# A change to a kernel

A Trainium2 kernel in raw Bass. Each change is traced through the code before it is run; then its result is given, and at the end why.

## The inputs

From the reference program:

~~~python
kernel_name = 'mk_decoder_postln_d1_seqx_r8_eb2bc0'
~~~

The reference program's inputs, by name, type and shape:

~~~text
x: float32 [2, 256, 512]
ctx_4096: float32 [2, 512, 512]
L0_attn_w_attn: float32 [512, 1536]
L0_attn_b_attn: float32 [1536]
L0_attn_w_proj: float32 [512, 512]
L0_attn_b_proj: float32 [512]
L0_xattn_Wq: float32 [512, 4096]
L0_xattn_Wk: float32 [512, 1024]
L0_xattn_Wv: float32 [512, 1024]
L0_xattn_Wo: float32 [4096, 512]
L0_xattn_q_norm_w: float32 [128]
L0_xattn_k_norm_w: float32 [128]
L0_ffn_up: float32 [16, 32, 128]
L0_ffn_down: float32 [16, 128, 32]
L0_ffn_perm: int32 [512]
~~~

## The kernel

This version passes the check below. Parts that the changes do not touch are left out, as marked.

~~~python
from contextlib import ExitStack
import concourse.bass as bass
from concourse import mybir
P = 128
ALU = mybir.AluOpType
ACT = mybir.ActivationFunctionType
AX = mybir.AxisListType
F32 = mybir.dt.float32
F32R = mybir.dt.float32r
I32 = mybir.dt.int32
B, S, D = 2, 256, 512
TOK = B * S
TT = TOK // P
# ... lines 14 to 17 left out
SA_HEADS, SA_DIM = 32, 16
SA_SCALE = 1.0 / SA_DIM
SLOPES = [2.0 ** (-(h + 1) / 4) for h in range(SA_HEADS)]
MASKED = -1e36
XH, KVH, HD = 32, 8, 128
GRP = XH // KVH
KEYS = C + S
KTL = KEYS // P
HALF = KEYS // 2
X_SCALE = float(HD) ** -0.5
RMS_EPS = 1e-6
FH, FD, FM = 16, 32, 128
HPT = P // FD
def three_passes(nc, out, a_hi, a_lo, b_hi, b_lo, first, last):
    nc.tensor.matmul(out, a_hi, b_hi, start=first, stop=False)
    nc.tensor.matmul(out, a_hi, b_lo, start=False, stop=False)
# ... lines 34 to 41 left out
    def sem(self, name):
        return self.ctx.enter_context(self.nc.semaphore(name))
HB = SA_HEADS * B
PER_TILE = P // SA_DIM
# ... lines 46 to 49 left out
def order_of_work():
    order = [("S", 0)]
    q, skipped = 0, set()
    for n in range(HB):
        if n + 1 < HB:
            order.append(("S", n + 1))
        if q not in skipped and (q % PARTS == 2 or q % (2 * PARTS) == PARTS + 4):
            skipped.add(q)
# ... lines 58 to 74 left out
    for q in range(q, ROWS * PARTS + 5):
# ... lines 76 to 78 left out
        order += [("Q", j) for j in range(TT) if q == ROWS * PARTS + (-1, 1, 4, 4)[j]]
# ... lines 80 to 87 left out
def self_attention_and_keys(nc, d, k):
    with ExitStack() as ctx:
# ... lines 90 to 99 left out
        v, att = k.q_sq, k.q
# ... lines 101 to 109 left out
        bias = t.sb("alibi", [P, 2, S])
        s_sb = t.sb("s_self", [P, 2, 3 * P])
        pT = t.sb("pT_self", [P, 2, 3 * P])
        mx = t.sb("mx_self", [P, 2, 2])
        nm = t.sb("nm_self", [P, 2, 2])
# ... lines 115 to 123 left out
        k_raw = t.sb("k_raw", [P, KVH, HD])
        k_sq = t.sb("k_sq", [P, KVH // 2, HD])
# ... lines 126 to 128 left out
        k_nrm = t.sb("k_nrm", [P, KVH, HD])
        kT_st = t.sb("kT_st", [P, 2, KVH, P])
        v_st = t.sb("v_st", [P, 2, KVH, HD])
        x, bank, ident = k.x, k.bank, k.ident
# ... lines 133 to 140 left out
        qk_ps, q_out, k_out = t.sem("qk_ps"), t.sem("q_out"), t.sem("k_out")
        v_ps, v_out = t.sem("v_ps"), t.sem("v_out")
        bias_made = t.sem("alibi_made")
        s_ps, s_half, s_out = t.sem("s_ps_self"), t.sem("s_half_self"), t.sem("s_out_self")
        nm_made, p_made = t.sem("nm_made_self"), t.sem("p_made_self")
        pt_ps, pt_out, o_ps = t.sem("pt_ps_self"), t.sem("pt_out_self"), t.sem("o_ps_self")
        rinv_made, att_out = t.sem("rinv_made_self"), t.sem("att_out")
        at_ps, at_hi, at_lo = t.sem("at_ps_self"), t.sem("at_hi_self"), t.sem("at_lo_self")
        y_ps, y_sum, y_stats, y_mv = t.sem("y_ps1"), t.sem("y_sum1"), t.sem("y_stats1"), t.sem("y_mv1")
        var_made, rstd_made, x1_made = t.sem("var_made1"), t.sem("rstd_made1"), t.sem("x1_made")
        x1t_ps, x1t_hi, x1t_lo = t.sem("x1t_ps"), t.sem("x1t_hi"), t.sem("x1t_lo")
        c_in = [t.sem("c_in0"), t.sem("c_in1")]
        ct_ps, ct_hi, ct_lo = t.sem("ct_ps"), t.sem("ct_hi"), t.sem("ct_lo")
        g_ps = t.sem("group_ps")
        kg_out, ksq_made, kss_made, kms_made = t.sem("kg_out"), t.sem("ksq_made"), t.sem("kss_made"), t.sem("kms_made")
# ... lines 156 to 164 stand in the diff
        ORDER = order_of_work()
        pairs = [(h, b) for h in range(SA_HEADS) for b in range(B)]
        GH = KVH // 2
        def tokens(j):
            return slice(j * P, (j + 1) * P)
        def split_of(p, i):
            return (w_hi[:, SLOT[p], i, :], w_lo[:, SLOT[p], i, :]) if p < 7 else (k.wq_hi[:, i, :], k.wq_lo[:, i, :])
        @block.sync
        def _(sp):
            def load_weights(p):
                name, g = (("w_attn", 0), ("w_attn", 1), ("w_attn", 2), ("Wk", 0), ("Wk", 1), ("Wv", 0), ("Wv", 1),
                           ("w_proj", 0), ("Wq", 0))[p]
                for i in range(KT):
                    split = KT * (p - 1) + i + 1
                    if p > 0 and split <= EARLY:
# ... lines 180 to 201 left out
            v_view = k.v_dram.rearrange("h p (n e) -> p h n e", e=HD)
            k_view = k.kT_dram.rearrange("h p (n e) -> p h n e", e=P)
            for n in range(ROWS):
                at = n % 2 * KTL + n // 2
# ... lines 206 to 212 left out
                sp.dma_start(v_view[:, :, at, :], v_st[:, n % 2, :, :]).then_inc(v_store[n % 2], 16)
                sp.wait_ge(kt_out, 2 * n + 2)
                sp.dma_start(k_view[:, :, at, :], kT_st[:, n % 2, :, :]).then_inc(k_store[n % 2], 16)
# ... lines 216 to 220 left out
        def _(pool):
# ... lines 222 to 236 left out
            def alibi(h):
                if h >= 2:
                    pool.wait_ge(s_out, 2 * (h - 1))
                nc.gpsimd.tensor_scalar(bias[:, h % 2, :], rel[:], SLOPES[h] / SA_SCALE, 1.0, ALU.mult, ALU.mult)\
# ... lines 241 to 259 left out
        def _(act):
# ... lines 261 to 267 left out
            def exponentials(n):
                h, b = pairs[n]
                act.wait_ge(nm_made, n + 1)
                for qt, (a, e) in enumerate(((0, P), (P, 3 * P))):
                    nc.scalar.activation(s_sb[:, n % 2, a:e], s_sb[:, n % 2, a:e], ACT.Exp,
                                         bias=nm[:, n % 2, qt:qt + 1], scale=SA_SCALE,
                                         accum_out=rsum[:, 2 * b + qt, h:h + 1]).then_inc(p_made, 1)
            def part(n, r):
                if r in (2, 4):
                    g = r // 2 - 1
                    w = slice(GH * g, GH * (g + 1))
                    if n >= 1:
# ... lines 280 to 282 left out
                        nc.scalar.activation(kT_st[:, (n - 1) % 2, w, :].rearrange("p h e -> p (h e)"),
                                             bank[:, TRANSPOSED, :], ACT.Copy, scale=nw[:]).then_inc(kt_out, 1)
# ... lines 285 to 307 left out
            for m in range(KT):
                act.wait_ge(qk_ps, m + 1)
                nc.scalar.activation(qT[:, m, :], bank[:, 4 + m, :], ACT.Identity, bias=cols[:, m:m + 1])\
# ... lines 311 to 322 left out
            for what, a in ORDER:
                if what == "S":
                    exponentials(a)
# ... lines 326 to 344 left out
                elif what == "Q":
                    act.wait_ge(q_ps, a + 1)
                    nc.scalar.activation(k.q[:, a, :], bank[:, a, :], ACT.Copy).then_inc(q_rows_out, 1)
        @block.vector
        def _(dve):
# ... lines 350 to 355 left out
            nc.vector.tensor_scalar(odd[:], even[:], -1.0, 1.0, ALU.mult, ALU.add).then_inc(mask, 1)
# ... lines 357 to 364 left out
            def softmax_shift(n):
# ... lines 366 to 368 left out
                for qt, (a, e, rel0) in enumerate(((0, P, P), (P, 3 * P, 0))):
                    nc.vector.tensor_tensor_reduce(out=s_sb[:, n % 2, a:e], in0=bank[:, n % 2, a:e],
                                                   in1=bias[:, h % 2, rel0:S], scale=1.0, scalar=-3e38,
                                                   op0=ALU.add, op1=ALU.max,
                                                   accum_out=mx[:, n % 2, qt:qt + 1])\
# ... lines 374 to 376 left out
                nc.vector.tensor_scalar(nm[:, n % 2, :], mx[:, n % 2, :], -SA_SCALE, None, ALU.mult)\
# ... lines 378 to 383 left out
            def take_attention(m):
                w = slice(PER_TILE * m, PER_TILE * (m + 1))
# ... lines 386 to 389 left out
                nc.vector.tensor_tensor(att[:, :, m * P:(m + 1) * P].rearrange("p t (h e) -> p t h e", e=SA_DIM),
                                        bank[:, 4, :].rearrange("p (t h e) -> p t h e", t=TT, e=SA_DIM),
                                        rinv[:, :, w].rearrange("p t (h a) -> p t h a", a=1)
                                        .to_broadcast([P, TT, PER_TILE, SA_DIM]), ALU.mult).then_inc(att_out, 1)
# ... lines 394 to 399 left out
            def part(n, r):
# ... lines 401 to 404 left out
                if r in (3, 5):
                    g = r // 2 - 1
                    dve.wait_ge(ksq_made, 2 * n + g + 1)
                    nc.vector.tensor_reduce(k_ss[:, GH * g:GH * (g + 1)], k_sq[:], AX.X, ALU.add).then_inc(kss_made, 1)
                if r == 5:
                    dve.wait_ge(kss_made, 2 * n + 2)
                    nc.vector.tensor_scalar(k_ms[:], k_ss[:], 1.0 / HD, RMS_EPS, ALU.mult, ALU.add).then_inc(kms_made, 1)
# ... lines 412 to 415 left out
                elif r == 7:
# ... lines 417 to 419 left out
                    nc.vector.tensor_tensor(k_nrm[:], k_raw[:], k_inv[:].rearrange("p (h a) -> p h a", a=1)
                                            .to_broadcast([P, KVH, HD]), ALU.mult).then_inc(knrm_made, 1)
# ... lines 422 to 429 left out
            nc.vector.tensor_tensor(nw[:], cols[:, 2 * KT:2 * KT + 1], cols[:, 2 * KT + 1:2 * KT + 2], ALU.mult)\
# ... lines 431 to 434 left out
            for m in range(KT):
                dve.wait_ge(qk_ps, KT + m + 1)
                for dst, keep in ((kT_even, even), (kT_odd, odd)):
                    nc.vector.tensor_scalar(dst[:, m, :], bank[:, 4 + m, :], cols[:, KT + m:KT + m + 1],
                                            keep[:], ALU.add, ALU.mult).then_inc(k_out, 1)
            context_lo(0)
            for what, a in vector_order(ORDER):
# ... lines 442 to 454 left out
                elif what == "Y":
                    done = LN_ORDER.index(a) + 1
                    dve.wait_ge(y_ps, done)
                    nc.vector.tensor_tensor(x[:, a, :], bank[:, a, :], x[:, a, :], ALU.add).then_inc(y_sum, 1)
                    dve.wait_ge(y_sum, done)
                    nc.vector.bn_stats(stats[:, a, :], x[:, a, :]).then_inc(y_stats, 1)
                    dve.wait_ge(y_stats, done)
                    nc.vector.bn_aggr(mv[:, a, :], stats[:, a, :]).then_inc(y_mv, 1)
                    dve.wait_ge(y_mv, done)
                    nc.vector.tensor_scalar(var[:, a:a + 1], mv[:, a, 1:2], LN_EPS, None, ALU.add).then_inc(var_made, 1)
                elif what == "LN":
                    dve.wait_ge(rstd_made, LN_ORDER.index(a) + 1)
                    nc.vector.tensor_scalar(x[:, a, :], x[:, a, :], mv[:, a, 0:1], rstd[:, a:a + 1],
                                            ALU.subtract, ALU.mult).then_inc(x1_made, 1)
                elif what == "XT":
                    done = LN_ORDER.index(a) + 1
                    dve.wait_ge(x1t_hi, done)
                    nc.vector.tensor_tensor(xT_lo[:, :, tokens(a)], bank[:, a, :].rearrange("p (k t) -> p k t", k=KT),
                                            f32(xT_hi[:, :, tokens(a)]), ALU.subtract).then_inc(x1t_lo, 1)
                elif what == "WQ":
                    for i in range(KT):
# ... lines 476 to 494 stand in the diff
            for j in range(TT):
                pe.wait_ge(x_in[j], 16)
                for i in range(KT):
                    last = nc.tensor.transpose(bank[:, j, tokens(i)], x[:, j, i * P:(i + 1) * P], ident[:])
                last.then_inc(xt_ps, 1)
            pe.wait_ge(xt_lo, TT)
            for m in range(2 * KT):
                if m == 1:
                    pe.wait_ge(bias_in, 64)
                    nc.tensor.transpose(bank[:, 7, 0:2 * KT + 2], col_rows[:], ident[0:2 * KT + 2, 0:2 * KT + 2])\
                        .then_inc(col_ps, 1)
                if m == 3:
                    pe.wait_ge(col_out, 1)
                if m >= KT:
                    pe.wait_ge(q_out, m - KT + 1)
# ... lines 510 to 524 left out
            def scores(n):
                h, b = pairs[n]
                m, r = h // PER_TILE, 32 * (h % PER_TILE // 2)
                keys = kT_odd if h % 2 else kT_even
                if n >= 2:
                    pe.wait_ge(s_out, n - 1)
                nc.tensor.matmul(bank[:, n % 2, 0:P], qT[r:r + 32, m, b * S:b * S + P],
                                 keys[r:r + 32, m, b * S:b * S + P], start=True, stop=True)
                nc.tensor.matmul(bank[:, n % 2, P:3 * P], qT[r:r + 32, m, b * S + P:b * S + S],
                                 keys[r:r + 32, m, b * S:b * S + S], start=True, stop=True).then_inc(s_ps, 1)
# ... lines 535 to 541 left out
            def weigh_values(n):
                h, b = pairs[n]
                w = slice(h * SA_DIM, (h + 1) * SA_DIM)
# ... lines 545 to 547 left out
                for qt, kt, start, stop in ((0, 0, True, True), (1, 0, True, False), (1, 1, False, True)):
                    at = (2 * b + qt) * P + h % PER_TILE * SA_DIM
                    last = nc.tensor.matmul(bank[:, 4, at:at + SA_DIM], pT[:, n % 2, tokens(qt + kt)],
# ... lines 551 to 599 left out
            for what, a in ORDER:
                if what == "S":
                    scores(a)
# ... lines 603 to 626 left out
                        last = nc.tensor.transpose(bank[:, a, tokens(i)], x[:, a, i * P:(i + 1) * P], ident[:])
                    last.then_inc(x1t_ps, 1)
                elif what == "Q":
                    if a == 0:
                        pe.wait_ge(x1t_lo, TT)
                        pe.wait_ge(wq_los, KT)
                    for i in range(KT):
                        last = three_passes(nc, bank[:, a, :], xT_hi[:, i, tokens(a)], xT_lo[:, i, tokens(a)],
                                            k.wq_hi[:, i, :], k.wq_lo[:, i, :], i == 0, i == KT - 1)
                    last.then_inc(q_ps, 1)
UNITS = 2 * B
UT = 4
TILES = UNITS * UT
PIECE = 4
RING = 3
FILLERS = ((("W", 2), ("QT", 2), ("QT", 3), ("W", 3)),
# ... lines 643 to 648 stand in the diff
    def __init__(self, i, first=False, more=True, ahead=True):
        self.i, self.first, self.more, self.ahead = i, first, more, ahead
        begin, shift = (self.BEFORE, 0) if first else (self.BEFORE - 2 + self.EACH * i, self.BEFORE - 2)
        shift = self.BEFORE if first else shift
        self.use, self.bank = {}, {}
        n = 0
        for s in range(UNITS):
            for what, a in self.tensor_order(s):
                if what in ("T", "Q", "QT", "W"):
                    self.use[s, what, a] = begin + n
                    self.bank[s, what, a] = 4 + (shift + n) % RING
                    n += 1
        self.end = begin + n
# ... lines 662 to 668 stand in the diff
        return kept
    def scored(self, s):
        return self.more or s < UNITS - 1
    def tensor_order(self, s):
        f = self.fillers(s)
        order = [("T", 0), ("S", 0), ("T", 1), f[0], f[1], ("T", 2), ("O", 0), ("S", 1), ("T", 3), ("O", 1),
                 ("S", 2), ("T", 4), ("O", 2), ("S", 3), ("T", 5), ("O", 3), f[2], f[3], ("O", 4), ("O", 5)]
        return [e for e in order if e is not None and (e[0] != "S" or self.scored(s))]
    def scalar_order(self, s):
        f = self.fillers(s)
        order = [("T", 0), ("T", 1), ("E", 0), f[0], f[1], ("T", 2), ("T", 3), ("E", 1), ("T", 4), ("E", 2),
                 ("T", 5), ("E", 3), f[2], f[3], ("O", 0)]
        return [e for e in order if e is not None and (e[0] != "E" or self.scored(s))]
    def vector_order(self, s):
        f = self.fillers(s)
# ... lines 684 to 687 left out
def cross_attention(nc, d, k):
    with ExitStack() as ctx:
# ... lines 690 to 697 left out
        wo_raw = t.sb("wo_raw", [P, GRP, D])
        wo_hi = t.sb("wo_hi", [P, GRP, D], F32R)
        wo_lo = t.sb("wo_lo", [P, GRP, D], F32R)
        q, q_sq, q_ss, q_ms, q_inv, q_rms, minus_half = k.q, k.q_sq, k.q_ss, k.q_ms, k.q_inv, k.q_rms, k.minus_half
        qT_hi = t.sb("qT_hi", [P, GRP, TOK], F32R)
        qT_lo = t.sb("qT_lo", [P, GRP, TOK], F32R)
        prob = t.sb("prob", [P, 2 * UT, KEYS])
        mx = t.sb("x_mx", [P, 2 * UT])
        nm = t.sb("x_nm", [P, 2 * UT])
        rsum = t.sb("x_rsum", [P, 2 * UT])
        rinv = t.sb("x_rinv", [P, 2 * UT])
        pT_hi = t.sb("pT_hi", [P, KTL, UT * P], F32R)
        pT_lo = t.sb("pT_lo", [P, KTL, UT * P], F32R)
        oT_hi = t.sb("oT_hi", [P, GRP, TOK], F32R)
        oT_lo = t.sb("oT_lo", [P, GRP, TOK], F32R)
        x, bank, ident = k.x, k.bank, k.ident
        k_in = k.k_in
        v_in = [t.sem("xv_in0"), t.sem("xv_in1")]
        wq_in, wo_in = t.sem("wq_in"), t.sem("wo_in")
        piece_hi = t.sem("piece_hi")
        k_split, v_split, wq_split, wo_split = t.sem("xk_split"), t.sem("xv_split"), t.sem("wq_split"), t.sem("wo_split")
        ring_full = t.sem("ring_full")
# ... lines 720 to 725 stand in the diff
        s_full, mx_made, nm_made = t.sem("s_full"), t.sem("x_mx_made"), t.sem("x_nm_made")
        exp_made, rinv_made, prob_made = t.sem("exp_made"), t.sem("x_rinv_made"), t.sem("prob_made")
        pt_his = t.sem("pt_his")
        o_full, o_his, o_out = t.sem("o_full"), t.sem("o_his"), t.sem("o_out")
        x_stats, x_mv, var_made, rstd_made, x2_made = (t.sem("x_stats"), t.sem("x_mv"), t.sem("x_var"), t.sem("x_rstd"),
                                                       t.sem("x2_made"))
        perm_in, index_made, perm_made, matrix_made = (t.sem("perm_in"), t.sem("index_made"), t.sem("perm_made"),
                                                       t.sem("matrix_made"))
        perm_row_i, perm_row, index_row = wq_raw[:, 0, :].bitcast(I32), wq_raw[:, 1, :], wq_raw[:, 2, :]
        perm_cols_i, perm_cols = wq_raw[:, 3, 0:KT].bitcast(I32), wq_raw[:, 3, KT:2 * KT]
        index_col = wq_raw[:, 3, 2 * KT:3 * KT]
        block = ctx.enter_context(nc.Block())
        def turns(eng, body):
            body(Turn(0, first=True))
            with eng.Fori(1, KVH - 2) as i:
                body(Turn(i))
            body(Turn(KVH - 2, ahead=False))
            body(Turn(KVH - 1, more=False, ahead=False))
        def first_bank(use):
            return 4 + use % RING
        last_use = Turn(KVH - 1, more=False, ahead=False).end
# ... lines 747 to 749 left out
        def column(u, j):
            g, tt = tile_of(u, j)
            return slice(tt * GRP + g, tt * GRP + g + 1)
        def columns(b):
            return slice(2 * b * GRP, 2 * (b + 1) * GRP)
        @block.sync
        def _(sp):
            wq_view = d["Wq"].rearrange("(k p) (h n) -> h p k n", p=P, n=D)
            wo_view = d["Wo"].rearrange("(h g p) n -> h p g n", p=HD, g=GRP)
# ... lines 759 to 804 left out
        def _(pool):
            awaited = pool.alloc_register("awaited")
            def wait_alone(sem, value):
                if not isinstance(value, int):
                    pool.reg_mov(awaited, value)
                    value = awaited
                pool.wait_ge(begun, 1)
                pool.wait_ge(sem, value)
            def split(hi, lo, raw, count, done):
                nc.gpsimd.tensor_scalar(hi, raw, 1.0, 1.0, ALU.mult, ALU.mult).then_inc(piece_hi, 1)
                pool.wait_ge(piece_hi, count + 1)
                nc.gpsimd.tensor_tensor(lo, raw, f32(hi), ALU.subtract).then_inc(done, 1)
            def keys(b, piece, i, count):
                w = slice(piece * HALF, (piece + 1) * HALF)
                wait_alone(k_in[b], 16 * i + 16)
                split(k_hi[:, b, w], k_lo[:, b, w], k_raw[b][:, w], count, k_split)
            def values(b, piece, i, count):
                w = slice(piece * HALF, (piece + 1) * HALF)
                wait_alone(v_in[b], 16 * i + 16)
                split(v_hi[:, b, w], v_lo[:, b, w], v_raw[:, b, w], count, v_split)
            def query_weights(piece, i, count):
                wait_alone(wq_in, 16 * i)
                split(wq_hi[:, piece, :], wq_lo[:, piece, :], wq_raw[:, piece, :], count, wq_split)
            def output_weights(piece, i, count):
                wait_alone(wo_in, 16 * i + 16)
                split(wo_hi[:, piece, :], wo_lo[:, piece, :], wo_raw[:, piece, :], count, wo_split)
            def inverse_rms(b, i):
                pool.wait_ge(ms_made, 2 * i + b - 1)
                nc.gpsimd.tensor_tensor(q_inv[:, columns(b)], q_ms[:, columns(b)], minus_half[:, columns(b)], ALU.pow)\
                    .then_inc(inv_made, 1)
            def norm(n, s):
# ... lines 836 to 848 stand in the diff
                i, c = turn.i, turn.pieces
                def norms(s, tiles):
                    for j in tiles:
                        norm(TILES * i + UT * (s + 1) + j, UT * ((s + 1) % 2) + j)
                norms(0, (0,))
                if not turn.first:
                    wait_alone(o_full, UNITS * i)
                values(1, 0, i, c)
# ... lines 857 to 863 stand in the diff
                output_weights(2, i, c + 4)
                norms(1, (1, 2, 3))
                output_weights(3, i, c + 5)
                if turn.more:
                    for p in range(2):
                        keys(0, p, i + 1, c + 6 + p)
                norms(2, (0,))
                if turn.more:
                    wait_alone(o_full, UNITS * i + 2)
                    values(0, 0, i + 1, c + 8)
                norms(2, (1, 2, 3))
                if turn.more:
                    inverse_rms(0, i + 1)
                    values(0, 1, i + 1, c + 9)
                    for p in range(2):
                        keys(1, p, i + 1, c + 10 + p)
                    norms(3, (0,))
                    if turn.ahead:
                        wait_alone(ring_full, turn.use[3, "Q", 3] + 1)
# ... lines 883 to 898 left out
            for i in range(KT):
                nc.gpsimd.tensor_scalar(k.gather[:, i, :], perm_row, index_col[:, i:i + 1], None, ALU.is_equal)\
                    .then_inc(matrix_made, 1)
                nc.gpsimd.tensor_scalar(k.scatter[:, i, :], index_row, perm_cols[:, i:i + 1], None, ALU.is_equal)\
                    .then_inc(matrix_made, 1)
            for i in range(TT):
                pool.wait_ge(var_made, i + 1)
                nc.gpsimd.tensor_tensor(k.rstd[:, i:i + 1], k.var[:, i:i + 1], minus_half[:, 0:1], ALU.pow)\
                    .then_inc(rstd_made, 1)
        @block.scalar
        def _(act):
            def take_queries(tt, use, at):
                act.wait_ge(ring_full, use + 1)
                nc.scalar.activation(q[:, tt, :], bank[:, at, :], ACT.Copy).then_inc(q_out, 1)
            def split_queries(tt, use, at):
# ... lines 914 to 924 stand in the diff
            act.wait_ge(k_in[0], 16)
            for p in range(2):
# ... lines 927 to 939 stand in the diff
                                .then_inc(pt_his, 1)
                        elif what == "Q":
                            take_queries(a, turn.use[s, what, a], turn.bank[s, what, a])
                        elif what == "QT":
                            split_queries(a, turn.use[s, what, a], turn.bank[s, what, a])
                        elif what == "O":
                            act.wait_ge(o_full, UNITS * i + s + 1)
                            g, rows = 2 * (s % 2), slice(s // 2 * S, (s // 2 + 1) * S)
                            nc.scalar.activation(oT_hi[:, g:g + 2, rows], bank[:, 7, :].rearrange("p (g t) -> p g t", g=2),
                                                 ACT.Copy).then_inc(o_his, 1)
            turns(act, body)
        @block.vector
        def _(dve):
            nc.vector.memset(flag[:], 0.0).then_inc(begun, 1)
            def sum_squares(tt, i, use, at):
                dve.wait_ge(q_out, TT * i + tt + 1 - TT)
                for g in range(GRP):
                    w = slice(g * HD, (g + 1) * HD)
                    nc.vector.tensor_tensor_reduce(out=q_sq[:, tt, w], in0=bank[:, at, w], in1=q[:, tt, w],
                                                   scale=1.0, scalar=0.0, op0=ALU.mult, op1=ALU.add,
                                                   accum_out=q_ss[:, tt * GRP + g:tt * GRP + g + 1])\
                        .then_inc(ring_out if g == GRP - 1 else ss_part, 1)
                if tt % 2:
                    dve.wait_ge(ss_part, (GRP - 1) * (TT * i + tt + 1 - TT))
                    dve.wait_ge(ring_out, use + 1)
                    nc.vector.tensor_scalar(q_ms[:, columns(tt // 2)], q_ss[:, columns(tt // 2)], 1.0 / HD, RMS_EPS,
                                            ALU.mult, ALU.add).then_inc(ms_made, 1)
            def query_scales(b, i):
                dve.wait_ge(inv_made, 2 * i + b - 1)
                nc.vector.tensor_scalar(q_rms[:, columns(b)], q_inv[:, columns(b)], X_SCALE, None, ALU.mult)\
                    .then_inc(rms_made, 1)
                dve.wait_ge(rms_made, 2 * i + b - 1)
            def split_queries(tt, i, at):
                dve.wait_ge(qt_his, TT * i + tt + 1)
# ... lines 974 to 983 stand in the diff
                                        ALU.mult, ALU.mult).then_inc(nm_made, 1)
            def invert_sum(n, u, j):
                s = UT * (u % 2) + j
                dve.wait_ge(exp_made, n + 1)
                nc.vector.reciprocal(rinv[:, s:s + 1], rsum[:, s:s + 1]).then_inc(rinv_made, 1)
# ... lines 989 to 994 stand in the diff
                w = slice(p * HALF, (p + 1) * HALF)
                dve.wait_ge(first_hi, p + 1)
                nc.vector.tensor_tensor(k_lo[:, 0, w], k_raw[0][:, w], f32(k_hi[:, 0, w]), ALU.subtract)\
                    .then_inc(k_split, 1)
            def statistics(i):
                nc.vector.bn_stats(k.stats[:, i, :], x[:, i, :]).then_inc(x_stats, 1)
                dve.wait_ge(x_stats, i + 1)
                nc.vector.bn_aggr(k.mv[:, 0, i, :], k.stats[:, i, :]).then_inc(x_mv, 1)
                dve.wait_ge(x_mv, i + 1)
                nc.vector.tensor_scalar(k.var[:, i:i + 1], k.mv[:, 0, i, 1:2], LN_EPS, None, ALU.add).then_inc(var_made, 1)
            def normalise(i):
                dve.wait_ge(rstd_made, i + 1)
                nc.vector.tensor_scalar(x[:, i, :], x[:, i, :], k.mv[:, 0, i, 0:1], k.rstd[:, i:i + 1],
                                        ALU.subtract, ALU.mult).then_inc(x2_made, 1)
            dve.wait_ge(first_inv, 1)
            nc.vector.tensor_scalar(q_rms[:], q_inv[:], X_SCALE, None, ALU.mult).then_inc(first_rms, 1)
# ... lines 1011 to 1017 stand in the diff
                i = turn.i
                for s in range(UNITS):
# ... lines 1020 to 1026 stand in the diff
                            dve.wait_ge(pt_his, KTL * (UNITS * i + s) + a + 1)
                            nc.vector.tensor_tensor(pT_lo[:, a, :], bank[:, turn.bank[s, what, a], :],
                                                    f32(pT_hi[:, a, :]), ALU.subtract).then_inc(ring_out, 1)
                        elif what == "Q":
                            sum_squares(a, i + 1, turn.use[s, what, a], turn.bank[s, what, a])
                        elif what == "QT":
                            split_queries(a, i if s == 0 else i + 1, turn.bank[s, what, a])
                        elif what == "W":
                            add_output(a, turn.use[s, what, a], turn.bank[s, what, a])
                        elif what == "O":
                            dve.wait_ge(o_his, UNITS * i + s + 1)
                            g, rows = 2 * (s % 2), slice(s // 2 * S, (s // 2 + 1) * S)
                            nc.vector.tensor_tensor(oT_lo[:, g:g + 2, rows],
                                                    bank[:, 7, :].rearrange("p (g t) -> p g t", g=2),
                                                    f32(oT_hi[:, g:g + 2, rows]), ALU.subtract).then_inc(o_out, 1)
                    if s == 0 and not turn.first:
                        query_scales(1, i)
                    if s == 2 and turn.more:
                        query_scales(0, i + 1)
                if not turn.more:
                    dve.wait_ge(ring_out, turn.use[3, "W", 1] + 1)
# ... lines 1048 to 1058 left out
        @block.tensor
        def _(pe):
            def ring_free(use):
                pe.wait_ge(ring_out, use - RING + 1)
            def queries(tt, use, at):
                ring_free(use)
                for m in range(KT):
                    w = slice(tt * P, (tt + 1) * P)
                    last = three_passes(nc, bank[:, at, :], k.x1_hi[:, m, w], k.x1_lo[:, m, w],
                                        wq_hi[:, m, :], wq_lo[:, m, :], m == 0, m == KT - 1)
                last.then_inc(ring_full, 1)
            def transposed_queries(tt, i, use, at, first=False):
                if not first:
                    pe.wait_ge(q_out, TT * i + tt + 1 - TT)
                if not (first and use < RING):
                    ring_free(use)
# ... lines 1075 to 1081 stand in the diff
                    pe.wait_ge(exp_made, n - 1)
# ... lines 1083 to 1089 stand in the diff
                pe.wait_ge(o_out, UNITS * i + 2 * (tt // 2) + 2)
                w = slice(tt * P, (tt + 1) * P)
                ring_free(use)
                for g in range(GRP):
                    last = three_passes(nc, bank[:, at, :], oT_hi[:, g, w], oT_lo[:, g, w],
                                        wo_hi[:, g, :], wo_lo[:, g, :], g == 0, g == GRP - 1)
                last.then_inc(ring_full, 1)
            for tt in range(2):
                transposed_queries(tt, 0, tt, first_bank(tt), first=True)
# ... lines 1099 to 1105 stand in the diff
                    u, b = (s + 1) % UNITS, s // 2
                    for what, a in turn.tensor_order(s):
                        use, at = turn.use.get((s, what, a)), turn.bank.get((s, what, a))
                        if what == "S":
                            if a == 0 and s == 1:
                                pe.wait_ge(k_split, PIECE * i + 4)
                                pe.wait_ge(ring_out, turn.use[0, "QT", 3] + 1)
# ... lines 1113 to 1125 stand in the diff
                        elif what == "O":
                            if a == 0:
                                if not (turn.first and s == 0):
                                    pe.wait_ge(o_out, UNITS * i + s)
                                pe.wait_ge(v_split, PIECE * i + 2 * b + 2)
                            pe.wait_ge(ring_out, turn.use[s, "T", a] + 1)
                            w = slice(a * HD, (a + 1) * HD)
                            last = three_passes(nc, bank[:, 7, :], v_hi[:, b, w], v_lo[:, b, w],
                                                pT_hi[:, a, :], pT_lo[:, a, :], a == 0, a == KTL - 1)
                            if a == KTL - 1:
                                last.then_inc(o_full, 1)
                        elif what == "Q":
                            if a == 0:
                                pe.wait_ge(wq_split, PIECE * i + PIECE)
# ... lines 1140 to 1146 stand in the diff
                                pe.wait_ge(wo_split, PIECE * i + PIECE)
                            output(a, i, use, at)
                if not turn.more:
                    for r in range(2):
                        output(2 + r, i, turn.end + r, last_banks[r])
            turns(pe, body)
AHEAD = 2
UP_AHEAD = 3
def feed_forward(nc, d, k):
    with ExitStack() as ctx:
        t = Tensors(nc, ctx)
        up = t.sb("up_w", [P, FH // HPT, FM])
        up_hi = t.sb("up_hi", [P, FH // HPT, FM], F32R)
        up_lo = t.sb("up_lo", [P, FH // HPT, FM], F32R)
        down = t.sb("down_w", [P, FH // HPT, HPT, FD])
        down_hi = t.sb("down_hi", [P, FH // HPT, HPT, HPT, FD], F32R)
# ... lines 1163 to 1173 left out
        x, bank, ident, gather, scatter = k.x, k.bank, k.ident, k.gather, k.scatter
# ... lines 1175 to 1184 left out
        def tokens(j):
            return slice(j * P, (j + 1) * P)
# ... lines 1187 to 1197 left out
        def _(pool):
            nc.gpsimd.memset(zeros[:], 0.0).then_inc(zero_made, 1)
            pool.wait_ge(up_in, 16)
            nc.gpsimd.tensor_scalar(up_hi[:], up[:], 1.0, 1.0, ALU.mult, ALU.mult).then_inc(up_his, 1)
# ... lines 1202 to 1204 left out
            for i in range(FH // HPT):
                for blocks in (down_hi, down_lo):
                    nc.gpsimd.tensor_scalar(blocks[:, i, :, :, :].rearrange("p q r e -> p (q r e)"), zeros[:], 1.0, 1.0,
                                            ALU.mult, ALU.mult).then_inc(cleared, 1)
            pool.wait_ge(cleared, 2 * FH // HPT)
            pool.wait_ge(down_in, 16)
            for r in range(HPT):
                nc.gpsimd.tensor_scalar(down_hi[:, :, r, r, :], down[:, :, r, :], 1.0, 1.0, ALU.mult, ALU.mult)\
# ... lines 1213 to 1246 left out
        def _(dve):
            def statistics(i):
# ... lines 1249 to 1252 left out
                nc.vector.tensor_scalar(k.var[:, TT + i:TT + i + 1], k.mv[:, 1, i, 1:2], LN_EPS, None, ALU.add)\
                    .then_inc(var_made, 1)
            def normalise(i):
                dve.wait_ge(rstd_made, i + 1)
                nc.vector.tensor_scalar(x[:, i, :], x[:, i, :], k.mv[:, 1, i, 0:1], k.rstd[:, TT + i:TT + i + 1],
                                        ALU.subtract, ALU.mult).then_inc(ln_made, 1)
# ... lines 1259 to 1279 left out
            for i in range(TT):
                dve.wait_ge(z_ps, i + 1)
                nc.vector.tensor_tensor(x[:, i, :], bank[:, i, :], x[:, i, :], ALU.add).then_inc(y_sum, 1)
# ... lines 1283 to 1288 left out
        def _(pe):
# ... lines 1290 to 1293 left out
            def permute(i, b):
                w = slice(b * S, (b + 1) * S)
# ... lines 1296 to 1301 left out
            def up_product(h):
                i, r = h // HPT, slice(FD * (h % HPT), FD * (h % HPT + 1))
# ... lines 1304 to 1332 left out
            for j in range(TT):
                w = slice(j * P, (j + 1) * P)
# ... lines 1335 to 1343 left out
def build(nc, d):
    with ExitStack() as ctx:
# ... lines 1346 to 1354 left out
        k.q_sq = t.sb("q_sq", [P, TT, D])
        k.k_raw0 = t.sb("xk_raw0", [P, KEYS])
        k.k_in = [t.sem("xk_in0"), t.sem("xk_in1")]
        k.q_ss = t.sb("q_ss", [P, TT * GRP])
        k.q_ms = t.sb("q_ms", [P, TT * GRP])
        k.q_inv = t.sb("q_inv", [P, TT * GRP])
        k.q_rms = t.sb("q_rms", [P, TT * GRP])
        k.minus_half = t.sb("minus_half", [P, TT * GRP])
# ... lines 1363 to 1369 left out
        k.bank = ctx.enter_context(nc.psum_tensor("bank", [P, 8, 512], F32))
        k.kT_dram = nc.dram_tensor("kT_by_head", [KVH, HD, B * KEYS], F32, kind="Internal").ap()
# ... lines 1372 to 1392 left out
~~~

## The check

Each version is built for the chip and then run in the instruction-level simulator with its race detector on. The run must end, and the outputs must be finite and agree with the reference within bounds. A version can fail by a data race, a semaphore race, a deadlock, NaN or inf, wrong values, a read of memory that it has not written, or a refusal by the build. The simulator fills memory that was never written with NaN and refuses most reads of bytes that still belong to an earlier tile.

## Change 1, to the kernel above

~~~diff
--- before.py
+++ after.py
@@ -156,9 +156,7 @@
         kinv_made, knrm_made = t.sem("kinv_made"), t.sem("knrm_made")
         vg_out = t.sem("vg_out")
         kt_ps, kt_out = t.sem("kt_ps"), t.sem("kt_out")
-        wq_los, q_ps, q_rows_out, ss_part, ss_last = (t.sem("wq_los"), t.sem("q_ps_cross"), t.sem("q_rows_out"),
-                                                      t.sem("ss_part1"), t.sem("ss_last1"))
-        ms_made = t.sem("ms_made1")
+        wq_los, q_ps, q_rows_out, ss_part = t.sem("wq_los"), t.sem("q_ps_cross"), t.sem("q_rows_out"), t.sem("ss_part1")
         k_store = [t.sem("k_store0"), t.sem("k_store1")]
         v_store = [t.sem("v_store0"), t.sem("v_store1")]
         block = ctx.enter_context(nc.Block())
@@ -476,19 +474,14 @@
                         dve.wait_ge(w_his, KT * 8 + i + 1)
                         nc.vector.tensor_tensor(k.wq_lo[:, i, :], w_raw[:, i, :], f32(k.wq_hi[:, i, :]), ALU.subtract)\
                             .then_inc(wq_los, 1)
-                elif what == "Q":
+                elif what == "Q" and a < TT - 1:
                     dve.wait_ge(q_rows_out, a + 1)
                     for g in range(GRP):
                         w = slice(g * HD, (g + 1) * HD)
                         nc.vector.tensor_tensor_reduce(out=k.q_sq[:, a, w], in0=bank[:, a, w], in1=k.q[:, a, w],
                                                        scale=1.0, scalar=0.0, op0=ALU.mult, op1=ALU.add,
                                                        accum_out=k.q_ss[:, a * GRP + g:a * GRP + g + 1])\
-                            .then_inc(ss_last if g == GRP - 1 else ss_part, 1)
-                    if a == TT - 1:
-                        dve.wait_ge(ss_part, (GRP - 1) * TT)
-                        dve.wait_ge(ss_last, TT)
-                        nc.vector.tensor_scalar(k.q_ms[:], k.q_ss[:], 1.0 / HD, RMS_EPS, ALU.mult, ALU.add)\
-                            .then_inc(ms_made, 1)
+                            .then_inc(ss_part, 1)
         @block.tensor
         def _(pe):
             pe.wait_ge(const, 5)
@@ -643,6 +636,10 @@
            (("Q", 0), None, None, ("Q", 1)),
            (("Q", 2), ("QT", 0), ("QT", 1), ("W", 0)),
            (("Q", 3), None, None, ("W", 1)))
+LAST_FILLERS = ((("W", 2), ("QT", 2), ("QT", 3), None),
+                (("W", 3), None, None, None),
+                (None, None, None, ("W", 0)),
+                (None, None, None, ("W", 1)))
 class Turn:
     BEFORE = 2
     EACH = UNITS * KTL + 2 * TT + TT
@@ -662,7 +659,7 @@
         self.pieces = 2 * PIECE + 4 * PIECE * i - (0 if more else PIECE)
     def fillers(self, s):
         kept = []
-        for f in FILLERS[s]:
+        for f in (FILLERS if self.more else LAST_FILLERS)[s]:
             from_before = s == 0 and f is not None and f[0] == "W"
             of_next = f is not None and (f[0] == "Q" or s == 2 and f[0] == "QT")
             kept.append(None if from_before and self.first or of_next and not self.more else f)
@@ -720,6 +717,7 @@
         ring_out = t.sem("ring_out")
         q_out, qt_his = t.sem("xq_out"), t.sem("qt_his")
         ss_part, ms_made = t.sem("ss_part"), t.sem("ms_made")
+        first_ss, first_ms = t.sem("first_ss"), t.sem("first_ms")
         first_hi, first_inv, first_rms = t.sem("first_keys_hi"), t.sem("first_inv"), t.sem("first_rms")
         flag, begun = t.sb("flag", [P, 1]), t.sem("begun")
         inv_made, rms_made = t.sem("inv_made"), t.sem("rms_made")
@@ -836,13 +834,14 @@
                 wait_alone(rinv_made, n + 1)
                 nc.gpsimd.tensor_scalar(prob[:, s, :], prob[:, s, :], rinv[:, s:s + 1], 1.0, ALU.mult, ALU.mult)\
                     .then_inc(prob_made, 1)
+            pool.wait_ge(first_ms, 1)
             nc.gpsimd.tensor_tensor(q_inv[:], q_ms[:], minus_half[:], ALU.pow).then_inc(first_inv, 1)
-            for p in range(2):
-                values(0, p, 0, p)
+            values(0, 0, 0, 0)
             for j in range(UT):
                 norm(j, j)
-                if j % 2:
-                    keys(1, j // 2, 0, 2 + j // 2)
+            values(0, 1, 0, 1)
+            for p in range(2):
+                keys(1, p, 0, 2 + p)
             for p in range(PIECE):
                 query_weights(p, 1, PIECE + p)
             def body(turn):
@@ -857,7 +856,7 @@
                 norms(0, (1, 2, 3))
                 values(1, 1, i, c + 1)
                 if not turn.first:
-                    wait_alone(ring_full, turn.use[0, "W", 3] + 1)
+                    wait_alone(ring_full, turn.use[0 if turn.more else 1, "W", 3] + 1)
                 for p in range(2):
                     output_weights(p, i, c + 2 + p)
                 norms(1, (0,))
@@ -914,11 +913,11 @@
                 act.wait_ge(ring_full, use + 1)
                 nc.scalar.activation(qT_hi[:, :, tt * P:(tt + 1) * P], bank[:, at, :].rearrange("p (g t) -> p g t", g=GRP),
                                      ACT.Copy).then_inc(qt_his, 1)
-            def exponentials(n, u, j):
+            def exponentials(n, u, j, at):
                 s = UT * (u % 2) + j
                 act.wait_ge(nm_made, n + 1)
                 nc.scalar.activation(prob[:, s, :].rearrange("p (a e) -> p a e", a=2),
-                                     bank[:, 2 * (j % 2):2 * (j % 2) + 2, 0:HALF], ACT.Exp, bias=nm[:, s:s + 1],
+                                     bank[:, at:at + 2, 0:HALF], ACT.Exp, bias=nm[:, s:s + 1],
                                      scale=q_rms[:, column(u, j)], accum_out=rsum[:, s:s + 1]).then_inc(exp_made, 1)
             for tt in range(2):
                 split_queries(tt, tt, first_bank(tt))
@@ -927,13 +926,13 @@
                 w = slice(p * HALF, (p + 1) * HALF)
                 nc.scalar.activation(k_hi[:, 0, w], k_raw[0][:, w], ACT.Copy).then_inc(first_hi, 1)
             for j in range(UT):
-                exponentials(j, 0, j)
+                exponentials(j, 0, j, 2 * j)
             def body(turn):
                 i = turn.i
                 for s in range(UNITS):
                     for what, a in turn.scalar_order(s):
                         if what == "E":
-                            exponentials(TILES * i + UT * (s + 1) + a, (s + 1) % UNITS, a)
+                            exponentials(TILES * i + UT * (s + 1) + a, (s + 1) % UNITS, a, 2 * (a % 2))
                         elif what == "T":
                             act.wait_ge(ring_full, turn.use[s, what, a] + 1)
                             nc.scalar.activation(pT_hi[:, a, :], bank[:, turn.bank[s, what, a], :], ACT.Copy)\
@@ -974,10 +973,10 @@
                 w = slice(tt * P, (tt + 1) * P)
                 nc.vector.tensor_tensor(qT_lo[:, :, w], bank[:, at, :].rearrange("p (g t) -> p g t", g=GRP),
                                         f32(qT_hi[:, :, w]), ALU.subtract).then_inc(ring_out, 1)
-            def shift(n, u, j):
+            def shift(n, u, j, at):
                 s = UT * (u % 2) + j
                 dve.wait_ge(s_full, n + 1)
-                nc.vector.reduce_max(mx[:, s:s + 1], bank[:, 2 * (j % 2):2 * (j % 2) + 2, 0:HALF], AX.XY)\
+                nc.vector.reduce_max(mx[:, s:s + 1], bank[:, at:at + 2, 0:HALF], AX.XY)\
                     .then_inc(mx_made, 1)
                 dve.wait_ge(mx_made, n + 1)
                 nc.vector.tensor_scalar(nm[:, s:s + 1], mx[:, s:s + 1], q_rms[:, column(u, j)], -1.0,
@@ -989,6 +988,14 @@
             def add_output(tt, use, at):
                 dve.wait_ge(ring_full, use + 1)
                 nc.vector.tensor_tensor(x[:, tt, :], bank[:, at, :], x[:, tt, :], ALU.add).then_inc(ring_out, 1)
+            for g in range(GRP):
+                w = slice(g * HD, (g + 1) * HD)
+                nc.vector.tensor_tensor_reduce(out=q_sq[:, TT - 1, w], in0=q[:, TT - 1, w], in1=q[:, TT - 1, w],
+                                               scale=1.0, scalar=0.0, op0=ALU.mult, op1=ALU.add,
+                                               accum_out=q_ss[:, (TT - 1) * GRP + g:(TT - 1) * GRP + g + 1])\
+                    .then_inc(first_ss, 1)
+            dve.wait_ge(first_ss, GRP)
+            nc.vector.tensor_scalar(q_ms[:], q_ss[:], 1.0 / HD, RMS_EPS, ALU.mult, ALU.add).then_inc(first_ms, 1)
             for tt in range(2):
                 split_queries(tt, 0, first_bank(tt))
             for p in range(2):
@@ -1011,7 +1018,7 @@
             dve.wait_ge(first_rms, 1)
             for j in range(UT + 1):
                 if j < UT:
-                    shift(j, 0, j)
+                    shift(j, 0, j, 2 * j)
                 if j > 0:
                     invert_sum(j - 1, 0, j - 1)
             def body(turn):
@@ -1020,7 +1027,7 @@
                     u, n = (s + 1) % UNITS, TILES * i + UT * (s + 1)
                     for what, a in turn.vector_order(s):
                         if what == "M":
-                            shift(n + a, u, a)
+                            shift(n + a, u, a, 2 * (a % 2))
                         elif what == "I":
                             invert_sum(n + a, u, a)
                         elif what == "T":
@@ -1075,7 +1082,7 @@
                 for g in range(GRP):
                     last = nc.tensor.transpose(bank[:, at, g * P:(g + 1) * P], q[:, tt, g * HD:(g + 1) * HD], ident[:])
                 last.then_inc(ring_full, 1)
-            def scores(n, u, j, early):
+            def scores(n, u, j, at, early=False):
                 g, tt = tile_of(u, j)
                 b, w = u // 2, slice(tt * P, (tt + 1) * P)
                 if not early:
@@ -1083,7 +1090,7 @@
                 for a_hi, k_part, start, stop in ((qT_hi, k_hi, True, False), (qT_hi, k_lo, False, False),
                                                   (qT_lo, k_hi, False, True)):
                     for c in range(2):
-                        last = nc.tensor.matmul(bank[:, 2 * (j % 2) + c, 0:HALF], a_hi[:, g, w],
+                        last = nc.tensor.matmul(bank[:, at + c, 0:HALF], a_hi[:, g, w],
                                                 k_part[:, b, c * HALF:(c + 1) * HALF], start=start, stop=stop)
                 last.then_inc(s_full, 1)
             def output(tt, i, use, at):
@@ -1099,7 +1106,7 @@
             pe.wait_ge(ring_out, Turn.BEFORE)
             pe.wait_ge(k_split, 2)
             for j in range(UT):
-                scores(j, 0, j, j < 2)
+                scores(j, 0, j, 2 * j, early=True)
             def body(turn):
                 i = turn.i
                 for s in range(UNITS):
@@ -1113,13 +1120,15 @@
                             if a == 0 and s == 3:
                                 pe.wait_ge(k_split, PIECE * i + 6)
                                 pe.wait_ge(ring_out, turn.use[2, "QT", 1] + 1)
-                            scores(TILES * i + UT * (s + 1) + a, u, a, False)
+                            scores(TILES * i + UT * (s + 1) + a, u, a, 2 * (a % 2))
                         elif what == "T":
-                            if a == 0:
-                                pe.wait_ge(prob_made, TILES * i + UT * (s + 1))
                             if not (turn.first and use < RING):
                                 ring_free(use)
                             for j in range(UT):
+                                if a == 0 and turn.first and s == 0 and j == 0:
+                                    pe.wait_ge(prob_made, UT)
+                                elif a == 0:
+                                    pe.wait_ge(prob_made, TILES * i + UT * s + j + 1)
                                 last = nc.tensor.transpose(bank[:, at, j * P:(j + 1) * P],
                                                            prob[:, UT * (s % 2) + j, a * P:(a + 1) * P], ident[:])
                             last.then_inc(ring_full, 1)
@@ -1140,7 +1149,7 @@
                             queries(a, use, at)
                         elif what == "QT":
                             transposed_queries(a, i if s == 0 else i + 1, use, at, turn.first and s == 0)
-                        elif what == "W" and s == 0:
+                        elif what == "W" and s < 2:
                             output(a, i - 1, use, at)
                         elif what == "W":
                             if a == 0:
~~~

### Trace

1. Hunks in order.
 - Self-attention sems: `ss_last` and `ms_made1` are gone, `ss_part` stays.
 - Self vector "Q": rows 0..2 only. The waits on `ss_part` and `ss_last` and the `k.q_ms` write are removed.
 - `LAST_FILLERS` for the turn with `more=False`: W3 moves from s=0 to s=1.
 - New sems `first_ss` and `first_ms`.
 - Pool prologue: waits `first_ms`, then values(0,0), four norms, values(0,1), keys(1,0..1).
 - Pool body: the last turn waits on `use[1,"W",3]`.
 - Scalar `exponentials`, vector `shift` and tensor `scores` take a bank `at`; the prologue uses 2*j, so banks 0..7.
 - Vector prologue: row 3 of `q_ss`, then `q_ms`.
 - Tensor: `prob_made` is waited per tile in T with a=0; W with s<2 uses i-1.

2. Row 3 statistics. Who writes `q[:, 3, :]` before the new reduces read it? The self block's scalar engine: `activation(k.q[:, a, :], ...).then_inc(q_rows_out, 1)`. For a=3 no printed wait now consumes that increment, so the order rests on the end of the block. The old code shows what that boundary carries: `q_ms` was written by the vector engine with `ms_made`, a local name nothing printed waited on, and Pool read `q_ms` in the next block. A wait hidden in a left-out line would now be a missing name, so the boundary itself ordered that write. Scalar to vector for row 3 is the same kind of crossing, as are columns 0..11 of `q_ss` and the scalar read of bank 3.

3. Columns: row 3 covers q_ss 12..15 and self rows 0..2 cover 0..11, so `q_ms[:]` reads 16 written columns. `dve.wait_ge(first_ss, GRP)` needs 4 and the loop gives 4. This wait matters because the Trainium skill, on VectorE, says the drain does not make a same-engine read after write safe. The operands are SBUF, the same tensor twice, so both start in one quadrant. `q` is a Copy of the bank that fed in0 before, so the values are the same.

4. Later writers of those bytes. Pool reads `q_ms` after `wait_ge(first_ms, 1)` and posts `first_inv`; the vector engine waits on it before the turns, so the turn-0 rewrites of `q_ms` and `q_ss` are ordered. Can scalar `take_queries(3)` overwrite `q` row 3 too early? It waits on `ring_full` from `queries`, which needs `wq_split` 4, posted by Pool after `first_ms`. Closed. `v` shares `q_sq` in the self block only; the boundary separates them. Whether another cross-block buffer shares `q_sq` is in left-out lines.

5. Pool prologue counts. values(0,0) count 0, values(0,1) count 1, keys 2 and 3, weights 4..7; `piece_hi` is waited at 1..8 in that order. The first turn begins with pieces = 2*4 + 0 = 8. It matches.
 Can Pool's keys(1) increments satisfy the tensor engine's `wait_ge(k_split, 2)` in place of the two vector ones? Keys(1,0) follows norm(3), which waits on `rinv_made` 4, hence exponentials, hence scores issued after that wait. Closed. The norms need nothing from values(0,1), so there is no cycle. `first_ms` depends on vector work alone.

6. Prologue banks. Transposed queries use banks 4 and 5 (uses 0, 1). Scores j=0: 0,1; j=1: 2,3; j=2: 4,5; j=3: 6,7. Banks 4 and 5 are read by scalar (qT_hi), then vector (qT_lo, `ring_out`). The line `pe.wait_ge(ring_out, Turn.BEFORE)` waits for 2 before any score. Banks 6 and 7 have no earlier user here. Each score has its own pair, so `early=True` without an `exp_made` wait overwrites nothing. Each `start=True` clears its own bank only, and the two banks hold different groups.

7. First trip of the turns. T0 of s=0 is use 2, bank 4+2%3 = 6, and skips `ring_free`. Is score tile 3 still being read there? The new branch waits `prob_made` >= UT = 4 at j=0. Norm 3 waits on `rinv_made` 4, the reciprocal on `exp_made` 4, the exponential on `nm_made` 4, that on `mx_made` 4. All reads of banks 4..7 are then over. T1 is use 3, bank 4: `ring_free` asks for ring_out 1, and the same prob wait covers tile 2. O0 in bank 7 comes later still. S0 is n=4 in bank 0, waiting exp_made 3; S1 is n=5 in bank 2, waiting 4: tiles 0 and 1 are done.

8. Per-tile prob waits. Turn i, s, j asks 16i + 4s + j + 1. For i=0, s=1, j=0 that is 5; norms(0,(0,)) gives n=4, slot 4, and the transpose reads slot 4*(1%2)+0 = 4. For i=3, s=2, j=3: 48+8+4 = 60, n=59, produced by norms(1, ...), slot 3. For i=7, s=3, j=3: 128, the last norm. Pool posts these in order, so the threshold names one tile. The a>=1 transposes follow the j=3 wait on the same queue. Exponentials rewrite a slot only after `s_full` of a score issued behind the last transposes of that slot; the skill on TensorE says matmuls complete in program order. Closed.

9. Last turn. Order s=0: T0 S0 T1 W2 QT2 T2 ... QT3 O4 O5; s=1: T0 S0 T1 W3 T2 ...; s=2 ends with W0 O4 O5 and s=3 with W1 O4 O5. The use count is 24+2+2+2 = 30, as before, so `turn.end` and the final banks are unchanged. Starting at 252, use 252+n maps to bank 4+n%3, consistent. First turn: 24+2+4+2+2 = 34, from 2 to 36, as the second turn expects.

10. W3 at s=1 calls output(3, 6, ...): the o_out wait is 24+2+2 = 28. It reads oT rows 384:512 and turn 6's wo_hi. oT writes at s=0 and s=1 touch rows 0:256; s=2 writes 256:512 after `o_full` 31, behind W3 in tensor order. Does Pool replace wo_hi first? It waits ring_full `use[1,"W",3]`+1, exactly W3. The key exists, since the last turn builds it at s=1, and the old key would not.

11. Does Pool waiting there starve the tensor engine? Before W3, the tensor engine needs prob_made 112+4+4 = 120, given by norms(0,...) ahead of the wait; k_split 32, from turn 6's keys; exp_made 119; v_split for O of s=0, already posted. S0 at s=1 also wants ring_out past use[0,"QT",3], still in s=0. None needs norms(1). The vector position of f[0] and f[3] is in left-out lines, but every other turn already has an f[0] filler at s=1 and an absent f[3] at s=0 in turn 0. W0 wants wo_split 32, which Pool reaches before norms(2). The sync engine's waits are left out.

12. Names and space. All calls of `scores`, `shift` and `exponentials` carry `at`. Two semaphores are dropped and two added; there is no new SBUF. Middle-turn banks 2*(a%2) equal the old ones.

13. Nothing found fails. The riskiest new access is T0 of turn 0 writing bank 6, which held score tile 3, with no ring wait; it is closed by `pe.wait_ge(prob_made, UT)`. Next is the read of `q` row 3 across the block boundary, closed by the boundary that already carried `q_ms`. What remains uncertain is the sync code and the vector order. The forecast is a pass.

Verdict before the run: it passes the check (chance of passing: 87 in 100).

### Result

The version passed the check.

## Why change 1 passed

A near version failed with a data race:

~~~text
PsumBankConflict: PSUM bank conflict (core 0): DVE READ(bank) and the earlier PE WRITE(bank) both use PSUM bank 6, partitions 0-31, and nothing orders them: the earlier instruction is PE instruction #1546 and engine DVE is only synchronized with PE instructions through #1545.
Prior Instruction I-6091 :  PE Matmult wait:S[prob_made]>=1 out=[dt.float32@bank_set+3072:[[4096, 128], [1, 128]]] in=[dt.float32@ident_set:[[128, 128], [1, 128]], dt.float32@prob_set:[[6144, 128], [1, 128]]] start_tensor_calc=True stop_tensor_calc=True is_transpose=True tile_size=(128, 128) tile_position=(0, 0) 
[cut]
~~~

From that version to this one:

~~~diff
--- before.py
+++ after.py
@@ -837,10 +837,10 @@
             pool.wait_ge(first_ms, 1)
             nc.gpsimd.tensor_tensor(q_inv[:], q_ms[:], minus_half[:], ALU.pow).then_inc(first_inv, 1)
-            for p in range(2):
-                values(0, p, 0, p)
+            values(0, 0, 0, 0)
             for j in range(UT):
                 norm(j, j)
-                if j % 2:
-                    keys(1, j // 2, 0, 2 + j // 2)
+            values(0, 1, 0, 1)
+            for p in range(2):
+                keys(1, p, 0, 2 + p)
             for p in range(PIECE):
                 query_weights(p, 1, PIECE + p)
@@ -1126,5 +1126,7 @@
                                 ring_free(use)
                             for j in range(UT):
-                                if a == 0:
+                                if a == 0 and turn.first and s == 0 and j == 0:
+                                    pe.wait_ge(prob_made, UT)
+                                elif a == 0:
                                     pe.wait_ge(prob_made, TILES * i + UT * s + j + 1)
                                 last = nc.tensor.transpose(bank[:, at, j * P:(j + 1) * P],
~~~

The change spreads the four opening score tiles over all eight PSUM banks, so score tile 3 sits in banks 6 and 7. The first transpose of the turns is use 2. It lands in bank 4 + 2 % 3 = 6 and skips its ring wait through `if not (turn.first and use < RING)`. Only the probability wait stands between it and the readers of tile 3. `pe.wait_ge(prob_made, UT)` asks for 4. The fourth normalisation follows `rinv_made` 4, `exp_made` 4, `nm_made` 4 and `mx_made` 4, so both the maximum and the exponential of tile 3 have finished reading.

The near version waited only for tile j + 1, hence 1 at j = 0. Its message shows this: a PE transpose with `wait:S[prob_made]>=1` writes at +3072 elements, which is 6 * 512, bank 6. A DVE read of bank 6 is synchronised only through PE #1545, one instruction earlier. The read is likely the `reduce_max` of `shift(3, 0, 3, 6)`.

The deciding rule comes from the message, and the Trainium skill's PSUM page agrees: two engines on one bank and quadrant must be ordered. The raised threshold removes the conflict. The new Pool order leaves that threshold's meaning unchanged, so it does not decide the case.

On a chip. No chip run of this version is shown, and a pass in the simulator leaves that open.

The trace in hindsight. The forecast was right. Step 7 decided it: bank 6, the skipped `ring_free`, and the chain from `prob_made` 4 back to `mx_made` 4 all recount correctly. It also names the access that raced in the near version. The recounts of 8 pieces, 30 and 34 uses, start 252, and waits 28, 60, 120 and 128 agree with the code.

Step 2 inferred that the block boundary orders row 3 of `q`, and step 11 left the vector filler positions and the sync waits open. The pass settles these doubts for the simulator only.

To carry over. When opening tiles are moved into banks that a ring also uses, take the first ring uses that skip the ring wait, compute their banks, and check that the remaining wait implies every reader of the tile in that bank is done. A wait for an earlier tile's result does not cover a later tile.
